# Slot count per round lowered from 24 to 16, with longer static loop heads and rebased semaphore counts in the general branch of the last layer

A Trainium2 kernel in raw Bass, reviewed for correctness before it was run.

## The reference

~~~python
import numpy as np
import jax
import jax.numpy as jnp
def _softmax(x, axis=-1):
    return jax.nn.softmax(x, axis=axis)
def _gelu(x):
    return jax.nn.gelu(x, approximate=True)
def _silu(x):
    return jax.nn.silu(x)
def _sigmoid(x):
    return jax.nn.sigmoid(x)
def _layernorm(x, axis=-1, eps=1e-05):
    m = jnp.mean(x, axis=axis, keepdims=True)
    v = jnp.var(x, axis=axis, keepdims=True)
    return (x - m) / jnp.sqrt(v + eps)
def _scatter_add(tgt, idx, src, axis=0):
    return tgt.at[idx].add(src)
def _segment_sum(src, seg, n):
    return jax.ops.segment_sum(src, seg, n)
kernel_name = 'mk_adj_preln_d4_adj_r2_0491ed'
def setup_inputs(seed: int=0):
    np.random.seed(seed)
    _w = jnp.asarray
    def _rec_inputs():
        import jax
        import jax.numpy as jnp
        _gk = jax.random.key(seed)
        x = -0.0005207 + 1.001 * jax.random.normal(jax.random.fold_in(_gk, 1), (64, 128, 128), jnp.float32)
        _a = jax.random.bernoulli(jax.random.fold_in(_gk, 2), 0.03125, (64, 128, 128))
        _a = jnp.logical_or(_a, jnp.swapaxes(_a, -1, -2))
        _a = jnp.logical_or(_a, jnp.eye(128, dtype=bool))
        _af = _a.astype(jnp.float32)
        _af = _af * jax.random.uniform(jax.random.fold_in(_gk, 3), (64, 128, 128), jnp.float32, 0.05, 1)
        adj = _af
        return (x, adj)
    x, adj = _rec_inputs()
    def _L0_gnn_setup():
        import jax, jax.numpy as jnp
        import numpy as np
        B, N, DIN, DOUT = (8, 1024, 128, 128)
        key = jax.random.key(seed)
        k1, k2, k3, k4 = jax.random.split(key, 4)
        x = jax.random.normal(k1, (B, N, DIN), dtype=jnp.float32)
        adj = jax.random.uniform(k2, (B, N, N), dtype=jnp.float32)
        W = jax.random.normal(k3, (DIN, DOUT), dtype=jnp.float32) / np.sqrt(DIN)
        b = jax.random.normal(k4, (DOUT,), dtype=jnp.float32) * 0.01
        return {'x': x, 'adj': adj, 'W': W, 'b': b}
    _L0_gnn_all = _L0_gnn_setup()
    _L0_gnn_in = {k: v for k, v in _L0_gnn_all.items() if k in ('W', 'b')}
    del _L0_gnn_all
    def _L1_gnn_setup():
        import jax, jax.numpy as jnp
        import numpy as np
        B, N, NAB, NF, NG = (8, 128, 128, 128, 64)
        CUTOFF = 5.0
        LN2 = float(np.log(2.0))
        def ssp(x):
            return jax.nn.softplus(x) - LN2
        key = jax.random.key(seed)
        ks = jax.random.split(key, 12)
        r = jax.random.normal(ks[0], (B, N, NAB), dtype=jnp.float32)
        e = jax.random.uniform(ks[1], (B, N, N), dtype=jnp.float32) * CUTOFF
        A = (jax.random.uniform(ks[2], (B, N, N)) < 0.3).astype(jnp.float32)
        s = 0.05
        W1 = jax.random.normal(ks[3], (NF, NG), dtype=jnp.float32) * s
        b1 = jnp.zeros((NF,), jnp.float32)
        W2 = jax.random.normal(ks[4], (NF, NF), dtype=jnp.float32) * s
        b2 = jnp.zeros((NF,), jnp.float32)
        Wa = jax.random.normal(ks[5], (NF, NAB), dtype=jnp.float32) * s
        Wd1 = jax.random.normal(ks[6], (NAB, NF), dtype=jnp.float32) * s
        bd1 = jnp.zeros((NAB,), jnp.float32)
        Wd2 = jax.random.normal(ks[7], (NAB, NAB), dtype=jnp.float32) * s
        bd2 = jnp.zeros((NAB,), jnp.float32)
        return {'r': r, 'e': e, 'A': A, 'W1': W1, 'b1': b1, 'W2': W2, 'b2': b2, 'Wa': Wa, 'Wd1': Wd1, 'bd1': bd1, 'Wd2': Wd2, 'bd2': bd2}
    _L1_gnn_all = _L1_gnn_setup()
    _L1_gnn_in = {k: v for k, v in _L1_gnn_all.items() if k in ('W1', 'b1', 'W2', 'b2', 'Wa', 'Wd1', 'bd1', 'Wd2', 'bd2')}
    del _L1_gnn_all
    def _L2_gnn_setup():
        import jax, jax.numpy as jnp
        import numpy as np
        B, N, H = (8, 1024, 128)
        key = jax.random.key(seed)
        ks = jax.random.split(key, 8)
        s = 1.0 / np.sqrt(H)
        return {'h': jax.random.normal(ks[0], (B, N, H), dtype=jnp.float32), 'A': jax.random.uniform(ks[1], (B, N, N), dtype=jnp.float32), 'W1': jax.random.normal(ks[2], (H, H), dtype=jnp.float32) * s, 'b1': jnp.zeros((H,), dtype=jnp.float32), 'W2': jax.random.normal(ks[3], (H, H), dtype=jnp.float32) * s, 'b2': jnp.zeros((H,), dtype=jnp.float32), 'W_ih': jax.random.normal(ks[4], (3 * H, H), dtype=jnp.float32) * s, 'W_hh': jax.random.normal(ks[5], (3 * H, H), dtype=jnp.float32) * s, 'b_ih': jnp.zeros((3 * H,), dtype=jnp.float32), 'b_hh': jnp.zeros((3 * H,), dtype=jnp.float32)}
    _L2_gnn_all = _L2_gnn_setup()
    _L2_gnn_in = {k: v for k, v in _L2_gnn_all.items() if k in ('W1', 'b1', 'W2', 'b2', 'W_ih', 'W_hh', 'b_ih', 'b_hh')}
    del _L2_gnn_all
    def _L3_gnn_setup():
        import jax, jax.numpy as jnp
        import numpy as np
        B, N, D, OUT = (4, 256, 128, 128)
        key = jax.random.key(seed)
        k1, k2, k3, k4 = jax.random.split(key, 4)
        x = jax.random.normal(k1, (B, N, D), dtype=jnp.float32)
        adj = (jax.random.uniform(k2, (B, N, N)) < 0.5).astype(jnp.float32)
        W = jax.random.normal(k3, (2 * D, OUT), dtype=jnp.float32) * (1.0 / np.sqrt(2 * D))
        b = jax.random.normal(k4, (OUT,), dtype=jnp.float32) * 0.01
        return {'x': x, 'adj': adj, 'W': W, 'b': b}
    _L3_gnn_all = _L3_gnn_setup()
    _L3_gnn_in = {k: v for k, v in _L3_gnn_all.items() if k in ('W', 'b')}
    del _L3_gnn_all
    return {'x': x, 'adj': adj, 'L0_gnn_W': _L0_gnn_in['W'], 'L0_gnn_b': _L0_gnn_in['b'], 'L1_gnn_W1': _L1_gnn_in['W1'], 'L1_gnn_b1': _L1_gnn_in['b1'], 'L1_gnn_W2': _L1_gnn_in['W2'], 'L1_gnn_b2': _L1_gnn_in['b2'], 'L1_gnn_Wa': _L1_gnn_in['Wa'], 'L1_gnn_Wd1': _L1_gnn_in['Wd1'], 'L1_gnn_bd1': _L1_gnn_in['bd1'], 'L1_gnn_Wd2': _L1_gnn_in['Wd2'], 'L1_gnn_bd2': _L1_gnn_in['bd2'], 'L2_gnn_W1': _L2_gnn_in['W1'], 'L2_gnn_b1': _L2_gnn_in['b1'], 'L2_gnn_W2': _L2_gnn_in['W2'], 'L2_gnn_b2': _L2_gnn_in['b2'], 'L2_gnn_W_ih': _L2_gnn_in['W_ih'], 'L2_gnn_W_hh': _L2_gnn_in['W_hh'], 'L2_gnn_b_ih': _L2_gnn_in['b_ih'], 'L2_gnn_b_hh': _L2_gnn_in['b_hh'], 'L3_gnn_W': _L3_gnn_in['W'], 'L3_gnn_b': _L3_gnn_in['b']}
def reference(x, adj, L0_gnn_W, L0_gnn_b, L1_gnn_W1, L1_gnn_b1, L1_gnn_W2, L1_gnn_b2, L1_gnn_Wa, L1_gnn_Wd1, L1_gnn_bd1, L1_gnn_Wd2, L1_gnn_bd2, L2_gnn_W1, L2_gnn_b1, L2_gnn_W2, L2_gnn_b2, L2_gnn_W_ih, L2_gnn_W_hh, L2_gnn_b_ih, L2_gnn_b_hh, L3_gnn_W, L3_gnn_b):
    import jax
    import jax.numpy as jnp
    def _L0_gnn_ref(x, adj, W, b):
        import jax, jax.numpy as jnp
        import numpy as np
        B, N, DIN, DOUT = (8, 1024, 128, 128)
        degree = jnp.sum(adj, axis=2)
        d_norm = 1.0 / jnp.sqrt(degree + 1e-08)
        adj_norm = d_norm[:, :, None] * adj * d_norm[:, None, :]
        support = jnp.einsum('bnm,bmd->bnd', adj_norm, x)
        return support @ W + b
    def _L1_gnn_ref(r, e, A, W1, b1, W2, b2, Wa, Wd1, bd1, Wd2, bd2):
        import jax, jax.numpy as jnp
        import numpy as np
        B, N, NAB, NF, NG = (8, 128, 128, 128, 64)
        CUTOFF = 5.0
        LN2 = float(np.log(2.0))
        def ssp(x):
            return jax.nn.softplus(x) - LN2
        offsets = jnp.linspace(0.0, CUTOFF, NG, dtype=jnp.float32)
        width = offsets[1] - offsets[0]
        coeff = -0.5 / (width * width)
        diff = e[:, :, :, None] - offsets
        g = jnp.exp(coeff * diff * diff)
        h = ssp(jnp.einsum('bijg,fg->bijf', g, W1) + b1)
        Wf = jnp.einsum('bijf,gf->bijg', h, W2) + b2
        rf = jnp.einsum('bjd,fd->bjf', r, Wa)
        Am = A[:, :, :, None]
        Wf = Wf * Am
        y = jnp.einsum('bjf,bijf->bif', rf, Wf * Am)
        y = ssp(jnp.einsum('bif,df->bid', y, Wd1) + bd1)
        y = jnp.einsum('bid,ed->bie', y, Wd2) + bd2
        return y
    def _L2_gnn_ref(h, A, W1, b1, W2, b2, W_ih, W_hh, b_ih, b_hh):
        import jax, jax.numpy as jnp
        import numpy as np
        B, N, H = (8, 1024, 128)
        m = jax.nn.relu(jnp.einsum('bnh,oh->bno', h, W1) + b1)
        m = jax.nn.relu(jnp.einsum('bnh,oh->bno', m, W2) + b2)
        msg = jax.nn.relu(jnp.einsum('bnm,bmh->bnh', A, m))
        gx = jnp.einsum('bnh,oh->bno', msg, W_ih) + b_ih
        gh = jnp.einsum('bnh,oh->bno', h, W_hh) + b_hh
        gx_r, gx_z, gx_n = jnp.split(gx, 3, axis=-1)
        gh_r, gh_z, gh_n = jnp.split(gh, 3, axis=-1)
        r = jax.nn.sigmoid(gx_r + gh_r)
        z = jax.nn.sigmoid(gx_z + gh_z)
        n = jnp.tanh(gx_n + r * gh_n)
        return (1.0 - z) * n + z * h
    def _L3_gnn_ref(x, adj, W, b):
        import jax, jax.numpy as jnp
        import numpy as np
        B, N, D, OUT = (4, 256, 128, 128)
        d = x.shape[-1]
        W1, W2 = (W[:d], W[d:])
        p = jnp.einsum('bnd,do->bno', x, W1 - W2)
        q = jnp.einsum('bnd,do->bno', x, W2)
        pre = p[:, :, None, :] + q[:, None, :, :] + b
        h = jax.nn.relu(pre) * adj[..., None]
        return jnp.max(h, axis=2)
    h = jnp.maximum(_layernorm(x, axis=-1), 0.0)
    x = x + _L0_gnn_ref(h, adj, L0_gnn_W, L0_gnn_b)
    h = jnp.maximum(_layernorm(x, axis=-1), 0.0)
    x = x + _L1_gnn_ref(h, adj, adj, L1_gnn_W1, L1_gnn_b1, L1_gnn_W2, L1_gnn_b2, L1_gnn_Wa, L1_gnn_Wd1, L1_gnn_bd1, L1_gnn_Wd2, L1_gnn_bd2)
    h = jnp.maximum(_layernorm(x, axis=-1), 0.0)
    x = x + _L2_gnn_ref(h, adj, L2_gnn_W1, L2_gnn_b1, L2_gnn_W2, L2_gnn_b2, L2_gnn_W_ih, L2_gnn_W_hh, L2_gnn_b_ih, L2_gnn_b_hh)
    h = jnp.maximum(_layernorm(x, axis=-1), 0.0)
    x = x + _L3_gnn_ref(h, adj, L3_gnn_W, L3_gnn_b)
    return x
_drawn_inputs = setup_inputs
def setup_inputs(seed=0):
    import zlib
    import numpy as np
    out = dict(_drawn_inputs(seed))
    spreads = {'L1_gnn_b1': (0.0, 0.8),
     'L1_gnn_b2': (0.0, 0.542),
     'L1_gnn_bd1': (0.0, 1.334),
     'L1_gnn_bd2': (0.0, 0.603),
     'L2_gnn_b1': (0.0, 0.69),
     'L2_gnn_b2': (0.0, 0.699),
     'L2_gnn_b_ih': (0.0, 1.492),
     'L2_gnn_b_hh': (0.0, 2.0)}
    factors = {'L0_gnn_b': 6.502,
     'L1_gnn_W1': 8.0,
     'L1_gnn_W2': 8.0,
     'L1_gnn_Wa': 3.624,
     'L1_gnn_Wd1': 3.511,
     'L3_gnn_b': 64.0,
     'L2_gnn_W_hh': 2.997}
    for name, (base, spread) in spreads.items():
        noise = np.random.default_rng([zlib.crc32(name.encode()), seed]).standard_normal(out[name].shape)
        drawn = base * np.exp(spread * noise) if base else spread * noise
        out[name] = jnp.asarray(drawn.astype(out[name].dtype))
    for name, factor in factors.items():
        out[name] = (out[name] * factor).astype(out[name].dtype)
    return out
~~~

## The kernel before

This version passed the check below.

Parts that the change does not touch are left out, as marked.

~~~python
from contextlib import ExitStack
import numpy as np
import concourse.bass as bass
from concourse import mybir
F32 = mybir.dt.float32
BF16 = mybir.dt.bfloat16
I32 = mybir.dt.int32
ALU = mybir.AluOpType
ACT = mybir.ActivationFunctionType
AX = mybir.AxisListType
B, N, D = 64, 128, 128
NG = 64
GB = 4
G = B // GB
GC = GB * D
NS = 24
NR = -(-N // NS)
CH = 8
NC = NS // CH
CC = CH * N
HC = CC // 2
STEPS = B * NC
UNROLL = 2 * NC
NBK = NS // 4
NO_SLOT = 200.0
CUTOFF = 5.0
WIDTH = np.float32(CUTOFF) / np.float32(NG - 1)
COEFF = float(np.float32(-0.5) / (WIDTH * WIDTH))
LN2 = float(np.log(2.0))
SOFT_MAX = 20.0
LN_EPS = 1e-5
DEG_EPS = 1e-8
WA, W1, W2, WD1, WD2, M1, M2, IH, HH = 0, 1, 2, 3, 4, 5, 6, 7, 10
NW = 13
def wait(eng, sem, value, base=0):
    if isinstance(value, int) and value <= 0:
        return
    eng.wait_ge(sem, value + base)
def wait_apart(eng, sem, value, base=0, passed=None):
    wait(eng, sem, value, base)
    eng.sem_inc(passed, 1)
def active(h, n):
    return not isinstance(h, int) or 0 <= h < n
def group_steps(eng, body, depth):
    head = 2 if depth < 2 else 4
    for t in range(head):
        body(t, t % 2)
    with eng.Fori(0, (G - head) // 2) as i:
        for u in range(2):
            body(i * 2 + (head + u), u)
    for t in range(G, G + depth):
        body(t, t % 2)
def chunk_steps(eng, step, depth):
    for k in range(UNROLL):
        step(0, k, k)
    with eng.Fori(1, STEPS // UNROLL) as m:
        for k in range(UNROLL):
            step(m, k, m * UNROLL + k)
    for k in range(depth):
        step(STEPS // UNROLL, k, STEPS + k)
def graph_steps(eng, body, depth):
    for t in range(2):
        body(t, t % 2)
    with eng.Fori(0, (B - 2) // 2) as i:
        for u in range(2):
            body(i * 2 + (2 + u), u)
    for t in range(B, B + depth):
        body(t, t % 2)
def build(nc, io):
    ctx = ExitStack()
    with ctx:
        def sb(name, shape, dt=F32):
            return ctx.enter_context(nc.sbuf_tensor(name, shape, dt))
        def sem(name):
            return ctx.enter_context(nc.semaphore(name))
        X = sb("X", [128, B * D])
        AT = sb("AT", [128, B * N])
        YR = sb("YR", [128, 2, B * N])
        Y, R = YR[:, 0, :], YR[:, 1, :]
        RANK = sb("RANK", [128, B * N], BF16)
        IOTA = sb("IOTA", [128, NS * N], BF16)
        WT = sb("WT", [128, NW, 128])
        W0 = sb("W0", [128, 128])
        W3 = sb("W3", [128, 2, 128])
        ident = sb("ident", [128, 128])
        identb = sb("identb", [128, 128], BF16)
        after = sb("after", [128, 128], BF16)
        ones = sb("ones", [128, NG])
        ROWB = sb("ROWB", [128, 4, 128])
        COLB = sb("COLB", [128, 16])
        STAT = sb("STAT", [128, 3, B])
        STATB = sb("STATB", [128, 2, GB * 8 + 16])
        ONE = sb("ONE", [1, 128])
        MX = sb("MX", [128, 24])
        FLAG = sb("FLAG", [1, 8], I32)
        WORK = sb("WORK", [128, 14000])
        PS = ctx.enter_context(nc.psum_tensor("PS", [128, 8 * 512], F32))
        acD = nc.dram_tensor("ac_slots", (NR, B, NS, N), F32, kind="Internal").ap()
        b1c, b2c, bd1c, m1c = (COLB[:, k:k + 1] for k in range(4))
        brz = COLB[:, 4:6]
        bin_, bhn = COLB[:, 6:7], COLB[:, 9:10]
        offc = COLB[:, 10:11]
        bih, bhh = COLB[:, 4:7], COLB[:, 7:10]
        DEG, LNS, LNB = STAT[:, 0, :], STAT[:, 1, :], STAT[:, 2, :]
        def bank(k, n=1):
            return PS[:, k * 512:(k + n) * 512]
        class Carve:
            def __init__(self):
                self.at = 0
            def __call__(self, words, dt=F32):
                a = WORK[:, self.at:self.at + words]
                self.at += words
                assert self.at <= 14000, self.at
                return a if dt == F32 else a.bitcast(dt)
        def gsl(t, k=GC):
            return bass.ds(t * k, k)
        def by4(ap):
            return ap.rearrange("p (b n) -> p b n", b=GB)
        s_passed = sem("wait_passed")
        s_phase = sem("phase")
        s_gen = sem("general_round")
# ... lines 122 to 168 left out
        s_l3 = {n: sem(f"l3_{n}") for n in ("ac0", "ac1", "act", "ac", "oh", "c1", "r1", "c2", "c3",
                                            "z", "acc", "fold", "x")}
        s_gl = {n: sem(f"l3g_{n}") for n in ("ac", "act", "acs", "sh", "oh", "c1", "r1", "c2", "c3", "z",
                                             "acc", "fold", "x")}
        s_out = sem("out_stored")
        s_flag = sem("flag_made")
        def leave(eng, n):
            eng.drain().then_inc(s_phase, 1)
            eng.wait_ge(s_phase, 5 * n)
        def leave_round(eng, r):
            eng.drain().then_inc(s_gen, 1)
            wait_apart(eng, s_gen, r * 5, passed=s_passed)
        c = Carve()
        NATW = c(NW * 128).rearrange("p (w n) -> p w n", w=NW)
        W3N = c(256).rearrange("p (w n) -> p w n", w=2)
        ROWN = c(512)
        MLN2 = c(128)
        ADJ = [c(GC), c(GC)]
        MASK = [c(GC // 2, BF16), c(GC // 2, BF16)]
        SUMW2 = c(1)
        PINF = c(64)
        c = Carve()
        HB = [c(GC), c(GC)]
        TB = [c(GC), c(GC)]
        XB = [c(GC), c(GC)]
        UB = [c(GC), c(GC)]
        VB = [c(GC), c(GC)]
        RZ = [c(2 * GC), c(2 * GC)]
        NB_ = [c(GC), c(GC)]
        c = Carve()
        OH = [c(CC // 2, BF16), c(CC // 2, BF16)]
        PA = [c(CC), c(CC)]
        PA2 = [c(CC), c(CC)]
        ZC = c(HC)
        GA = [c(HC), c(HC)]
        SP = [c(CC), c(CC)]
        GS = [c(CC), c(CC)]
        HS = c((CH + 2) * N).rearrange("p (s i) -> p s i", i=N)
        RF = [c(128), c(128)]
        c = Carve()
        OH3 = [c(NS * N // 2, BF16).rearrange("p (s i) -> p s i", i=N) for _ in range(2)]
        PARTS = [c(3 * D, BF16).rearrange("p (k w n) -> p k w n", k=3, w=2) for _ in range(2)]
        REM = [c(2 * D).rearrange("p (w n) -> p w n", w=2) for _ in range(2)]
        ACT_ = [c(N), c(N)]
        AC = [c(NS), c(NS)]
        ACC = [c(GC).rearrange("p (s o) -> p s o", o=D) for _ in range(2)]
        SHR = c(N // 2, BF16)
        SHV = c(1)
        def general_rounds(eng, one_round, last_dma=False):
            many = eng.value_load(FLAG[0:1, 0:1], min_val=0, max_val=1)
            with eng.If(many > 0):
                with eng.Fori(1, NR) as r:
                    one_round(r)
                    if last_dma:
                        wait_apart(eng, s_acd, (r + 1) * (16 * STEPS), passed=s_passed)
                    leave_round(eng, r)
        block = ctx.enter_context(nc.Block())
        @block.sync
        def _(sp):
# ... lines 228 to 232 left out
            for h in range(2):
                sp.dma_start(NATW[:, W1, h * NG:(h + 1) * NG], io["L1_gnn_W1"]).then_inc(s_w, 16)
            for k in range(3):
                sp.dma_start(NATW[:, IH + k, :], io["L2_gnn_W_ih"][k * 128:(k + 1) * 128, :]).then_inc(s_w, 16)
                sp.dma_start(NATW[:, HH + k, :], io["L2_gnn_W_hh"][k * 128:(k + 1) * 128, :]).then_inc(s_w, 16)
            sp.dma_start(W0[:, :], io["L0_gnn_W"]).then_inc(s_w, 16)
            for k in range(2):
                sp.dma_start(W3N[:, k, :], io["L3_gnn_W"][k * 128:(k + 1) * 128, :]).then_inc(s_w, 16)
            for k, n in enumerate(("L0_gnn_b", "L1_gnn_bd2", "L3_gnn_b", "L2_gnn_b2")):
                sp.dma_start(ROWN[0:1, k * 128:(k + 1) * 128],
                             io[n].rearrange("(a n) -> a n", a=1)).then_inc(s_w, 16)
            for k, n in enumerate(("L1_gnn_b1", "L1_gnn_b2", "L1_gnn_bd1", "L2_gnn_b1")):
                sp.dma_start(COLB[:, k:k + 1], io[n].rearrange("(p a) -> p a", a=1)).then_inc(s_w, 16)
            for k in range(3):
                for n, at in (("L2_gnn_b_ih", 4), ("L2_gnn_b_hh", 7)):
                    sp.dma_start(COLB[:, at + k:at + k + 1],
                                 io[n][k * 128:(k + 1) * 128].rearrange("(p a) -> p a", a=1)).then_inc(s_w, 16)
            def load_adj(t, u):
                if not active(t, G):
                    return
                wait(sp, s_deg, t - 1)
                wait(sp, s_tp, t - 1)
                sp.dma_start(by4(ADJ[u]), io["adj"][bass.ds(t * GB, GB), :, :]
                             .rearrange("b i j -> i b j")).then_inc(s_adj[u], 16)
            group_steps(sp, load_adj, 0)
            leave(sp, 1)
            leave(sp, 2)
            leave(sp, 3)
            def save_ac(r, base):
                def step(m, k, t):
                    h = t - 1
                    if not active(h, STEPS):
                        return
                    b, ch = m * 2 + (k - 1) // NC, (k - 1) % NC
                    wait(sp, s_zc, h + 1, base)
                    dst = acD[r] if isinstance(r, int) else acD[bass.ds(r, 1)].rearrange("a b s i -> (a b) s i")
                    dst = dst[bass.ds(b, 1) if not isinstance(b, int) else slice(b, b + 1),
                              ch * CH:(ch + 1) * CH, :]
                    sp.dma_start(dst.rearrange("a (h s) i -> (a h) (s i)", h=2),
                                 ZC[0:NG + 1:NG, :]).then_inc(s_acd, 16)
                return step
            chunk_steps(sp, save_ac(0, 0), 1)
            sp.wait_ge(s_acd, 16 * STEPS)
            leave(sp, 4)
            general_rounds(sp, lambda r: chunk_steps(sp, save_ac(r, r * STEPS), 1), last_dma=True)
            leave(sp, 5)
            leave(sp, 6)
            leave(sp, 7)
            leave(sp, 8)
            leave(sp, 9)
            many = sp.value_load(FLAG[0:1, 0:1], min_val=0, max_val=1)
            with sp.If(many > 0):
                with sp.Fori(0, B) as b:
                    with sp.Fori(0, NR) as r:
                        wait(sp, s_gl["act"], b * NR + r)
                        sp.dma_start(ACT_[0][0:NS, :], acD.rearrange("r b s i -> (r b) s i")[bass.ds(r * B + b, 1)]
                                     .rearrange("a s i -> (a s) i")).then_inc(s_gl["ac"], 16)
            with sp.Else():
                def load_ac(t, u):
                    if active(t, B):
                        wait(sp, s_l3["act"], t - 1)
                        src = acD[0][bass.ds(t, 1)] if not isinstance(t, int) else acD[0][t:t + 1]
                        sp.dma_start(ACT_[u][0:NS, :], src.rearrange("a s i -> (a s) i"))\
                          .then_inc(s_l3[f"ac{u}"], 16)
                graph_steps(sp, load_ac, 0)
            leave(sp, 10)
            for k in range(G):
                sp.dma_start(io["out"][k * GB:(k + 1) * GB].rearrange("b n d -> n b d"),
                             by4(X[:, k * GC:(k + 1) * GC])).then_inc(s_out, 16)
            sp.wait_ge(s_out, 16 * G)
        @block.gpsimd
        def _(pool):
            nc.gpsimd.memset(ident[:, :], 0.0).then_inc(s_gp, 1)
            nc.gpsimd.memset(identb[:, :], 0.0).then_inc(s_gp, 1)
            nc.gpsimd.memset(after[:, :], 0.0).then_inc(s_gp, 1)
            nc.gpsimd.memset(ones[:, :], 1.0).then_inc(s_gp, 1)
            nc.gpsimd.memset(MLN2[:, :], -LN2).then_inc(s_gp, 1)
            nc.gpsimd.memset(PINF[:, :], -0.5).then_inc(s_gp, 1)
            nc.gpsimd.memset(MX[:, :], 0.0).then_inc(s_gp, 1)
            nc.gpsimd.memset(COLB[:, 11:16], -0.5).then_inc(s_gp, 1)
            nc.gpsimd.memset(ONE[:, :], 1.0).then_inc(s_gp, 1)
            pool.wait_ge(s_gp, 9)
            nc.gpsimd.affine_select(out=ident[:, :], in_=ident[:, :], compare_op=ALU.not_equal, fill=1.0,
                                    base=0, pattern=[[-1, 128]], channel_multiplier=1).then_inc(s_gp, 1)
            nc.gpsimd.affine_select(out=identb[:, :], in_=identb[:, :], compare_op=ALU.not_equal, fill=1.0,
                                    base=0, pattern=[[-1, 128]], channel_multiplier=1).then_inc(s_gp, 1)
            nc.gpsimd.affine_select(out=after[:, :], in_=after[:, :], compare_op=ALU.is_ge, fill=1.0,
                                    base=0, pattern=[[1, 128]], channel_multiplier=-1).then_inc(s_gp, 1)
            nc.gpsimd.iota(IOTA[:, :].rearrange("p (s i) -> p s i", i=N), pattern=[[1, NS], [0, N]], base=0,
                           channel_multiplier=0, allow_small_or_imprecise_dtypes=True).then_inc(s_gp, 1)
            for h in range(2):
                pool.wait_ge(s_gp, 13 + h)
                nc.gpsimd.iota(offc[h * NG:(h + 1) * NG, :], pattern=[[0, 1]], base=0, channel_multiplier=1,
                               allow_small_or_imprecise_dtypes=True).then_inc(s_gp, 1)
            pool.wait_ge(s_gp, 15)
            pool.wait_ge(s_d0, 1)
            nc.gpsimd.tensor_tensor(DEG, DEG, PINF, ALU.pow).then_inc(s_d0, 1)
            leave(pool, 1)
            def ln_root(layer, add_bias=None):
                base = layer * G
                def step(t, u):
                    if active(t, G):
                        wait(pool, s_var, t + 1, base)
                        v = LNS[:, bass.ds(t * GB, GB)]
                        nc.gpsimd.tensor_tensor(v, v, COLB[:, 11:15], ALU.pow).then_inc(s_rs, 1)
                    if add_bias is not None:
                        add_bias(t, u)
                return step
            def xb0(t, u):
# ... lines 342 to 350 left out
            def weigh(base, rbase):
                def step(m, k, t):
# ... lines 353 to 360 left out
                    wait(pool, s_oh, t + 1, base)
                    wait_apart(pool, s_z, t - 1, base, passed=s_passed)
                    nc.gpsimd.tensor_tensor(pa, OH[u].rearrange("p (s i) -> p s i", i=N), at, ALU.mult)\
                      .then_inc(s_pa, 1)
# ... lines 365 to 400 left out
        def _(dve):
# ... lines 402 to 432 left out
            dve.wait_ge(s_flag, 1)
            nc.vector.tensor_scalar(FLAG[0:1, 0:1], MX[0:1, G:G + 1], float(NS) - 0.5, None, ALU.is_gt)\
              .then_inc(s_flag, 1)
            leave(dve, 1)
            def ln_stats(layer, t, u):
# ... lines 438 to 440 left out
                for q in range(GB):
                    nc.vector.bn_stats(st[:, q, :], X[:, bass.ds(t * GC + q * D, D)]).then_inc(s_bn, 1)
                wait_apart(dve, s_bn, t * (2 * GB + 1) + GB, layer * G * (2 * GB + 1), passed=s_passed)
                for q in range(GB):
                    nc.vector.bn_aggr(mv[:, q, :], st[:, q, :]).then_inc(s_bn, 1)
# ... lines 446 to 481 left out
            def edges1(base, general):
                def step(m, k, t):
# ... lines 484 to 499 left out
                    if active(e, STEPS):
# ... lines 501 to 512 left out
                        elif ech % 2 == 1:
                            src = HS[:, 0:CH + 1, :]
                        else:
                            src = HS[:, 1:CH + 2, :]
                        if ech == NC - 1 and not general:
                            dst = Y[:, gsl(eb, N)]
                        else:
                            dst = HS[:, 0 if ech % 2 == 0 else CH + 1, :]
                        nc.vector.reduce_sum(dst, src.rearrange("p s i -> p i s"), AX.X).then_inc(s_red, 1)
                        if ech == NC - 1 and general:
# ... lines 523 to 525 left out
                    if active(h, STEPS):
                        wait(dve, s_ln, h + 1, base)
                        nc.vector.scalar_tensor_tensor(SP[u], bank(2, 2), b1c, SP[u], ALU.add, ALU.max)\
                          .then_inc(s_sp, 1)
                return step
            chunk_steps(dve, edges1(0, False), 4)
            leave(dve, 4)
            many = dve.value_load(FLAG[0:1, 0:1], min_val=0, max_val=1)
            with dve.If(many > 0):
                with dve.Fori(1, NR) as r:
                    nc.vector.tensor_scalar(IOTA[:, :], IOTA[:, :], float(NS), None, ALU.add).then_inc(s_io, 1)
                    dve.wait_ge(s_io, r)
                    chunk_steps(dve, edges1(r * STEPS, True), 4)
                    leave_round(dve, r)
            leave(dve, 5)
            def nodes1(t, u):
                if active(t, G):
                    wait(dve, s_p5[0], t + 1)
                    wait(dve, s_p5[5], t - 1)
                    nc.vector.tensor_scalar(TB[u], bank(u), bd1c, SOFT_MAX, ALU.add, ALU.min).then_inc(s_p5[1], 1)
                h = t - 1
                if active(h, G):
                    v = 1 - u
                    wait(dve, s_p5[3], h + 1)
                    nc.vector.scalar_tensor_tensor(TB[v], bank(v), bd1c, TB[v], ALU.add, ALU.max)\
                      .then_inc(s_p5[4], 1)
                e = t - 2
                if active(e, G):
                    wait(dve, s_p5[5], e + 1)
                    wait(dve, s_p5[7], e + 1)
                    nc.vector.tensor_tensor(X[:, gsl(e)], bank(2 + u), XB[u], ALU.add).then_inc(s_p5[6], 1)
            group_steps(dve, nodes1, 2)
            leave(dve, 6)
            def norm2(t, u):
                if active(t, G):
                    ln_stats(2, t, u)
                    ln_shift(2, t)
            group_steps(dve, norm2, 0)
            leave(dve, 7)
            def gates(t, u):
                h = t - 1
                if active(t, G):
                    wait(dve, s_p8[2], t + 1)
                    wait(dve, s_p8[1], t + 1)
                    wait(dve, s_p8[5], t - 1)
                    nc.vector.scalar_tensor_tensor(VB[u], bank(3), bhn, RZ[u][:, 0:GC], ALU.add, ALU.mult)\
                      .then_inc(s_p8[3], 1)
                    wait(dve, s_p8[3], t + 1)
                    nc.vector.tensor_tensor(VB[u], VB[u], bank(2), ALU.add).then_inc(s_p8[4], 1)
                if active(h, G):
                    wait(dve, s_p8[9], h + 1)
                    nc.vector.tensor_tensor(X[:, gsl(h)], bank(4 + (1 - u)), X[:, gsl(h)], ALU.add)\
                      .then_inc(s_p8[10], 1)
            group_steps(dve, gates, 1)
            leave(dve, 8)
            def norm3(t, u):
                if active(t, G):
                    ln_stats(3, t, u)
                    ln_shift(3, t)
                h = t - 1
                if active(h, G):
                    wait(dve, s_p9[2], h + 1)
                    pq = bank(4 if u else 6, 2).rearrange("p (b w n) -> p b w n", b=GB, w=2)
                    nc.vector.tensor_tensor(by4(Y[:, gsl(h)]), pq[:, :, 0, :],
                                            ROWB[:, 2:3, :].to_broadcast([128, GB, 128]), ALU.add)\
                      .then_inc(s_p9[3], 1)
                    nc.vector.tensor_copy(by4(R[:, gsl(h)]), pq[:, :, 1, :]).then_inc(s_p9[4], 1)
            group_steps(dve, norm3, 1)
            leave(dve, 9)
            many = dve.value_load(FLAG[0:1, 0:1], min_val=0, max_val=1)
            with dve.If(many > 0):
                nc.vector.memset(SHV[:, :], -float(NS) * NR).then_inc(s_gl["sh"], 1)
                nc.vector.tensor_scalar(IOTA[:, :], IOTA[:, :], -float(NS) * (NR - 1), None, ALU.add)\
                  .then_inc(s_gl["sh"], 1)
                with dve.Fori(0, B) as b:
                    wait(dve, s_gl["sh"], b * (2 * NR + 1) + 2)
                    nc.vector.tensor_scalar(SHV[:, :], SHV[:, :], float(NS) * (NR + 1), None, ALU.add)\
                      .then_inc(s_gl["sh"], 1)
                    y2 = YR[:, :, gsl(b, 128)]
                    wait(dve, s_gl["x"], b)
                    wait(dve, s_gl["z"], b * NR * NBK)
                    nc.vector.tensor_copy(PARTS[0][:, 0], y2).then_inc(s_gl["c1"], 1)
                    wait(dve, s_gl["c1"], b + 1)
                    nc.vector.tensor_tensor(REM[0], y2, PARTS[0][:, 0], ALU.subtract).then_inc(s_gl["r1"], 1)
                    wait(dve, s_gl["r1"], b + 1)
                    nc.vector.tensor_copy(PARTS[0][:, 1], REM[0]).then_inc(s_gl["c2"], 1)
                    wait(dve, s_gl["c2"], b + 1)
                    nc.vector.tensor_tensor(PARTS[0][:, 2], REM[0], PARTS[0][:, 1], ALU.subtract)\
                      .then_inc(s_gl["c3"], 1)
                    nc.vector.memset(ACC[0], 0.0).then_inc(s_gl["fold"], 1)
                    with dve.Fori(0, NR) as r:
                        n = b * NR + r
                        wait(dve, s_gl["sh"], b * (2 * NR + 1) + r * 2 + 3)
                        nc.vector.tensor_scalar(SHV[:, :], SHV[:, :], -float(NS), None, ALU.add)\
                          .then_inc(s_gl["sh"], 1)
                        wait(dve, s_gl["sh"], b * (2 * NR + 1) + r * 2 + 4)
                        nc.vector.tensor_scalar(SHR[:, :], RANK[:, gsl(b, N)], SHV[:, 0:1], None, ALU.add)\
                          .then_inc(s_gl["sh"], 1)
                        wait(dve, s_gl["sh"], b * (2 * NR + 1) + r * 2 + 5)
                        wait(dve, s_gl["z"], n * NBK)
                        nc.vector.tensor_tensor(
                            OH3[0], SHR[:, :].rearrange("p (a i) -> p a i", a=1).to_broadcast([128, NS, N]),
                            IOTA[:, :].rearrange("p (s i) -> p s i", i=N), ALU.is_equal)\
                          .then_inc(s_gl["oh"], 1)
                        wait(dve, s_gl["act"], n + 1)
                        wait(dve, s_gl["acc"], n * NBK)
                        nc.vector.tensor_scalar(AC[0], bank(6)[:, 0:NS], 0.0, None, ALU.max)\
                          .then_inc(s_gl["acs"], 1)
                        wait(dve, s_gl["acs"], n + 1)
                        wait(dve, s_gl["fold"], b * 3 + 1)
                        for kb in range(NBK):
                            wait(dve, s_gl["z"], n * NBK + kb + 1)
                            wait(dve, s_gl["acc"], n * NBK + kb)
                            for q in range(4):
                                s = kb * 4 + q
                                last = nc.vector.scalar_tensor_tensor(
                                    ACC[0][:, q, :], bank(kb % 2)[:, q * D:(q + 1) * D], AC[0][:, s:s + 1],
                                    ACC[0][:, q, :], ALU.mult, ALU.max)
                            last.then_inc(s_gl["acc"], 1)
                    wait(dve, s_gl["acc"], (b + 1) * (NR * NBK))
                    nc.vector.tensor_tensor(ACC[0][:, 0:2, :], ACC[0][:, 0:2, :], ACC[0][:, 2:4, :], ALU.max)\
                      .then_inc(s_gl["fold"], 1)
                    wait(dve, s_gl["fold"], b * 3 + 2)
                    nc.vector.tensor_tensor(ACC[0][:, 0, :], ACC[0][:, 0, :], ACC[0][:, 1, :], ALU.max)\
                      .then_inc(s_gl["fold"], 1)
                    wait(dve, s_gl["fold"], b * 3 + 3)
                    nc.vector.tensor_tensor(X[:, gsl(b, D)], X[:, gsl(b, D)], ACC[0][:, 0, :], ALU.add)\
                      .then_inc(s_gl["x"], 1)
            with dve.Else():
                def edges3(t, u):
                    if active(t, B):
                        wait(dve, s_l3["z"], (t - 1) * NBK)
                        nc.vector.tensor_tensor(
                            OH3[u], RANK[:, gsl(t, N)].rearrange("p (a i) -> p a i", a=1)
                            .to_broadcast([128, NS, N]), IOTA[:, :].rearrange("p (s i) -> p s i", i=N),
                            ALU.is_equal).then_inc(s_l3["oh"], 1)
                        y2 = YR[:, :, gsl(t, 128)]
                        wait(dve, s_l3["c1"], t + 1)
                        wait(dve, s_l3["c2"], t - 1)
                        nc.vector.tensor_tensor(REM[u], y2, PARTS[u][:, 0], ALU.subtract).then_inc(s_l3["r1"], 1)
                        wait(dve, s_l3["act"], t + 1)
                        nc.vector.tensor_scalar(AC[u], bank(6 + u)[:, 0:NS], 0.0, None, ALU.max)\
                          .then_inc(s_l3["ac"], 1)
                        wait(dve, s_l3["c2"], t + 1)
                        nc.vector.tensor_tensor(PARTS[u][:, 2], REM[u], PARTS[u][:, 1], ALU.subtract)\
                          .then_inc(s_l3["c3"], 1)
                    h = t - 1
                    if active(h, B):
                        v = 1 - u
                        a = ACC[v]
                        wait(dve, s_l3["ac"], h + 1)
                        for kb in range(NBK):
                            wait(dve, s_l3["z"], h * NBK + kb + 1)
                            if kb:
                                wait(dve, s_l3["acc"], h * NBK + kb)
                            for q in range(4):
                                s = kb * 4 + q
                                z = bank(kb % 6)[:, q * D:(q + 1) * D]
                                if kb == 0:
                                    last = nc.vector.tensor_scalar(a[:, q, :], z, AC[v][:, s:s + 1], 0.0,
                                                                   ALU.mult, ALU.max)
                                else:
                                    last = nc.vector.scalar_tensor_tensor(
                                        a[:, q, :], z, AC[v][:, s:s + 1], a[:, q, :], ALU.mult, ALU.max)
                            last.then_inc(s_l3["acc"], 1)
                        wait(dve, s_l3["acc"], (h + 1) * NBK)
                        nc.vector.tensor_tensor(a[:, 0:2, :], a[:, 0:2, :], a[:, 2:4, :], ALU.max)\
                          .then_inc(s_l3["fold"], 1)
                        wait(dve, s_l3["fold"], h * 2 + 1)
                        nc.vector.tensor_tensor(a[:, 0, :], a[:, 0, :], a[:, 1, :], ALU.max)\
                          .then_inc(s_l3["fold"], 1)
                        wait(dve, s_l3["fold"], h * 2 + 2)
                        nc.vector.tensor_tensor(X[:, gsl(h, D)], X[:, gsl(h, D)], a[:, 0, :], ALU.add)\
                          .then_inc(s_l3["x"], 1)
# ... lines 700 to 702 left out
        def _(act):
# ... lines 704 to 827 left out
            many = act.value_load(FLAG[0:1, 0:1], min_val=0, max_val=1)
            with act.If(many > 0):
                act.nop()
            with act.Else():
                def parts(t, u):
                    if active(t, B):
                        wait(act, s_l3["z"], (t - 1) * NBK)
                        nc.scalar.copy(PARTS[u][:, 0], YR[:, :, gsl(t, 128)]).then_inc(s_l3["c1"], 1)
                        wait(act, s_l3["r1"], t + 1)
# ... lines 837 to 840 left out
        def _(pe):
# ... lines 842 to 989 left out
            leave(pe, 7)
            def gates(t, u):
                if active(t, G):
                    msg, ht = Y[:, gsl(t)], R[:, gsl(t)]
                    wait(pe, s_p8[2], t)
                    for k in range(2):
                        mm(bank(k), WT[:, IH + k, :], msg, start=True, stop=False)
                        last = mm(bank(k), WT[:, HH + k, :], ht, start=False, stop=True)
                    last.then_inc(s_p8[0], 1)
                    wait(pe, s_p8[4], t)
                    mm(bank(2), WT[:, IH + 2, :], msg, start=True, stop=True)
                    mm(bank(3), WT[:, HH + 2, :], ht, start=True, stop=True).then_inc(s_p8[1], 1)
                h = t - 1
                if active(h, G):
                    v = 1 - u
                    wait(pe, s_p8[8], h + 1)
                    wait(pe, s_p8[10], h - 1)
                    for q in range(GB):
                        last = nc.tensor.transpose(bank(4 + v)[:, q * N:(q + 1) * N],
                                                   UB[v][:, q * D:(q + 1) * D], ident[:, :])
                    last.then_inc(s_p8[9], 1)
            group_steps(pe, gates, 1)
            leave(pe, 8)
            def into3(t, u):
                h = t - 1
                if active(h, G):
                    v = 1 - u
                    wait(pe, s_h, h + 1, 3 * G)
                    wait(pe, s_p9[1], h - 1)
                    transpose_h(v, bank(v), s_p9[0], 1)
                    wait(pe, s_p9[1], h + 1)
                    wait(pe, s_p9[4], h - 1)
                    pq = bank(6 if v else 4, 2)
                    for q in range(GB):
                        last = mm(pq[:, q * 256:(q + 1) * 256], TB[v][:, q * N:(q + 1) * N], W3[:, :, :],
                                  start=(q % 2 == 0), stop=True, skip_group_check=True)
                    last.then_inc(s_p9[2], 1)
            group_steps(pe, into3, 1)
            leave(pe, 9)
            def slots(parts, oh, zb, kb):
                for k in range(3):
                    mm(zb, identb[:, :], parts[:, k, 0:1, :].to_broadcast([128, 4, D]), start=(k == 0), stop=True,
                       skip_group_check=True)
                for q in range(4):
                    for k in range(3):
                        last = mm(zb[:, q * D:(q + 1) * D], oh[:, kb * 4 + q, :], parts[:, k, 1, :],
                                  start=False, stop=True, skip_group_check=True)
                return last
            many = pe.value_load(FLAG[0:1, 0:1], min_val=0, max_val=1)
            with pe.If(many > 0):
                with pe.Fori(0, B) as b:
                    with pe.Fori(0, NR) as r:
                        n = b * NR + r
                        wait(pe, s_gl["ac"], n * 16 + 16)
                        wait_apart(pe, s_gl["acs"], n, passed=s_passed)
                        nc.tensor.transpose(bank(6)[:, 0:NS], ACT_[0][0:NS, :], ident[0:NS, 0:NS])\
                            .then_inc(s_gl["act"], 1)
                        wait(pe, s_gl["oh"], n + 1)
                        wait(pe, s_gl["c3"], b + 1)
                        for kb in range(NBK):
                            wait(pe, s_gl["acc"], n * NBK + max(kb - 1, 0))
                            slots(PARTS[0], OH3[0], bank(kb % 2), kb).then_inc(s_gl["z"], 1)
            with pe.Else():
                def edges3(t, u):
                    if active(t, B):
                        pe.wait_ge(s_l3[f"ac{u}"], (t - u) * 8 + 16)
                        wait_apart(pe, s_l3["ac"], t - 1, passed=s_passed)
                        nc.tensor.transpose(bank(6 + u)[:, 0:NS], ACT_[u][0:NS, :], ident[0:NS, 0:NS])\
                            .then_inc(s_l3["act"], 1)
                    h = t - 1
                    if active(h, B):
                        v = 1 - u
                        wait(pe, s_l3["oh"], h + 1)
                        wait(pe, s_l3["c3"], h + 1)
                        for kb in range(NBK):
                            wait(pe, s_l3["acc"], (h - 1) * NBK + kb + 1)
                            slots(PARTS[v], OH3[v], bank(kb), kb).then_inc(s_l3["z"], 1)
                graph_steps(pe, edges3, 1)
            leave(pe, 10)
_INS = ['x', 'adj', 'L0_gnn_W', 'L0_gnn_b', 'L1_gnn_W1', 'L1_gnn_b1', 'L1_gnn_W2', 'L1_gnn_b2', 'L1_gnn_Wa',
        'L1_gnn_Wd1', 'L1_gnn_bd1', 'L1_gnn_Wd2', 'L1_gnn_bd2', 'L2_gnn_W1', 'L2_gnn_b1', 'L2_gnn_W2',
        'L2_gnn_b2', 'L2_gnn_W_ih', 'L2_gnn_W_hh', 'L2_gnn_b_ih', 'L2_gnn_b_hh', 'L3_gnn_W', 'L3_gnn_b']
def kernel(**inputs):
    import concourse.bacc as bacc
    from concourse.bass_utils import run_bass_kernel_spmd
    nc = bacc.Bacc("TRN2", target_bir_lowering=False, num_devices=1, dynamic_dma_scratch_size=1024)
    arrays, io = {}, {}
    for name in _INS:
        a = np.ascontiguousarray(inputs[name])
        arrays[name + "_dram"] = a
        io[name] = nc.dram_tensor(name + "_dram", a.shape, mybir.dt.from_np(a.dtype), kind="ExternalInput").ap()
    io["out"] = nc.dram_tensor("out_dram", (B, N, D), F32, kind="ExternalOutput").ap()
    build(nc, io)
    r = run_bass_kernel_spmd(nc, [arrays], core_ids=[0])
    return r.results[0]["out_dram"]
~~~

## The change

The change narrows the neighbour-slot window to 16, so each edge-layer round does less work and rows with more neighbours go through the general multi-round branch. In that branch the semaphores `act`, `acs`, `z` and `acc` get one initial increment and every wait on them moves up by one, so no loop trip waits for zero. The loop helpers peel four trips instead of two for the same reason. A wait on `x` that the other waits already cover is dropped.

~~~diff
--- before.py
+++ after.py
@@ -12,9 +12,9 @@
 NG = 64
 GB = 4
 G = B // GB
 GC = GB * D
-NS = 24
+NS = 16
 NR = -(-N // NS)
 CH = 8
 NC = NS // CH
 CC = CH * N
@@ -41,9 +41,9 @@
     eng.sem_inc(passed, 1)
 def active(h, n):
     return not isinstance(h, int) or 0 <= h < n
 def group_steps(eng, body, depth):
-    head = 2 if depth < 2 else 4
+    head = 4
     for t in range(head):
         body(t, t % 2)
     with eng.Fori(0, (G - head) // 2) as i:
         for u in range(2):
@@ -58,13 +58,13 @@
             step(m, k, m * UNROLL + k)
     for k in range(depth):
         step(STEPS // UNROLL, k, STEPS + k)
 def graph_steps(eng, body, depth):
-    for t in range(2):
+    for t in range(4):
         body(t, t % 2)
-    with eng.Fori(0, (B - 2) // 2) as i:
+    with eng.Fori(0, (B - 4) // 2) as i:
         for u in range(2):
-            body(i * 2 + (2 + u), u)
+            body(i * 2 + (4 + u), u)
     for t in range(B, B + depth):
         body(t, t % 2)
 def build(nc, io):
     ctx = ExitStack()
@@ -283,9 +283,9 @@
             many = sp.value_load(FLAG[0:1, 0:1], min_val=0, max_val=1)
             with sp.If(many > 0):
                 with sp.Fori(0, B) as b:
                     with sp.Fori(0, NR) as r:
-                        wait(sp, s_gl["act"], b * NR + r)
+                        wait(sp, s_gl["act"], b * NR + r + 1)
                         sp.dma_start(ACT_[0][0:NS, :], acD.rearrange("r b s i -> (r b) s i")[bass.ds(r * B + b, 1)]
                                      .rearrange("a s i -> (a s) i")).then_inc(s_gl["ac"], 16)
             with sp.Else():
                 def load_ac(t, u):
@@ -593,18 +593,19 @@
             group_steps(dve, norm3, 1)
             leave(dve, 9)
             many = dve.value_load(FLAG[0:1, 0:1], min_val=0, max_val=1)
             with dve.If(many > 0):
+                for n in ("act", "acs", "z", "acc"):
+                    dve.sem_inc(s_gl[n], 1)
                 nc.vector.memset(SHV[:, :], -float(NS) * NR).then_inc(s_gl["sh"], 1)
                 nc.vector.tensor_scalar(IOTA[:, :], IOTA[:, :], -float(NS) * (NR - 1), None, ALU.add)\
                   .then_inc(s_gl["sh"], 1)
                 with dve.Fori(0, B) as b:
                     wait(dve, s_gl["sh"], b * (2 * NR + 1) + 2)
                     nc.vector.tensor_scalar(SHV[:, :], SHV[:, :], float(NS) * (NR + 1), None, ALU.add)\
                       .then_inc(s_gl["sh"], 1)
                     y2 = YR[:, :, gsl(b, 128)]
-                    wait(dve, s_gl["x"], b)
-                    wait(dve, s_gl["z"], b * NR * NBK)
+                    wait(dve, s_gl["z"], b * (NR * NBK) + 1)
                     nc.vector.tensor_copy(PARTS[0][:, 0], y2).then_inc(s_gl["c1"], 1)
                     wait(dve, s_gl["c1"], b + 1)
                     nc.vector.tensor_tensor(REM[0], y2, PARTS[0][:, 0], ALU.subtract).then_inc(s_gl["r1"], 1)
                     wait(dve, s_gl["r1"], b + 1)
@@ -621,29 +622,29 @@
                         wait(dve, s_gl["sh"], b * (2 * NR + 1) + r * 2 + 4)
                         nc.vector.tensor_scalar(SHR[:, :], RANK[:, gsl(b, N)], SHV[:, 0:1], None, ALU.add)\
                           .then_inc(s_gl["sh"], 1)
                         wait(dve, s_gl["sh"], b * (2 * NR + 1) + r * 2 + 5)
-                        wait(dve, s_gl["z"], n * NBK)
+                        wait(dve, s_gl["z"], n * NBK + 1)
                         nc.vector.tensor_tensor(
                             OH3[0], SHR[:, :].rearrange("p (a i) -> p a i", a=1).to_broadcast([128, NS, N]),
                             IOTA[:, :].rearrange("p (s i) -> p s i", i=N), ALU.is_equal)\
                           .then_inc(s_gl["oh"], 1)
-                        wait(dve, s_gl["act"], n + 1)
-                        wait(dve, s_gl["acc"], n * NBK)
+                        wait(dve, s_gl["act"], n + 2)
+                        wait(dve, s_gl["acc"], n * NBK + 1)
                         nc.vector.tensor_scalar(AC[0], bank(6)[:, 0:NS], 0.0, None, ALU.max)\
                           .then_inc(s_gl["acs"], 1)
-                        wait(dve, s_gl["acs"], n + 1)
+                        wait(dve, s_gl["acs"], n + 2)
                         wait(dve, s_gl["fold"], b * 3 + 1)
                         for kb in range(NBK):
-                            wait(dve, s_gl["z"], n * NBK + kb + 1)
-                            wait(dve, s_gl["acc"], n * NBK + kb)
+                            wait(dve, s_gl["z"], n * NBK + kb + 2)
+                            wait(dve, s_gl["acc"], n * NBK + kb + 1)
                             for q in range(4):
                                 s = kb * 4 + q
                                 last = nc.vector.scalar_tensor_tensor(
                                     ACC[0][:, q, :], bank(kb % 2)[:, q * D:(q + 1) * D], AC[0][:, s:s + 1],
                                     ACC[0][:, q, :], ALU.mult, ALU.max)
                             last.then_inc(s_gl["acc"], 1)
-                    wait(dve, s_gl["acc"], (b + 1) * (NR * NBK))
+                    wait(dve, s_gl["acc"], (b + 1) * (NR * NBK) + 1)
                     nc.vector.tensor_tensor(ACC[0][:, 0:2, :], ACC[0][:, 0:2, :], ACC[0][:, 2:4, :], ALU.max)\
                       .then_inc(s_gl["fold"], 1)
                     wait(dve, s_gl["fold"], b * 3 + 2)
                     nc.vector.tensor_tensor(ACC[0][:, 0, :], ACC[0][:, 0, :], ACC[0][:, 1, :], ALU.max)\
@@ -1040,15 +1041,15 @@
                 with pe.Fori(0, B) as b:
                     with pe.Fori(0, NR) as r:
                         n = b * NR + r
                         wait(pe, s_gl["ac"], n * 16 + 16)
-                        wait_apart(pe, s_gl["acs"], n, passed=s_passed)
+                        wait_apart(pe, s_gl["acs"], n + 1, passed=s_passed)
                         nc.tensor.transpose(bank(6)[:, 0:NS], ACT_[0][0:NS, :], ident[0:NS, 0:NS])\
                             .then_inc(s_gl["act"], 1)
                         wait(pe, s_gl["oh"], n + 1)
                         wait(pe, s_gl["c3"], b + 1)
                         for kb in range(NBK):
-                            wait(pe, s_gl["acc"], n * NBK + max(kb - 1, 0))
+                            wait(pe, s_gl["acc"], n * NBK + max(kb - 1, 0) + 1)
                             slots(PARTS[0], OH3[0], bank(kb % 2), kb).then_inc(s_gl["z"], 1)
             with pe.Else():
                 def edges3(t, u):
                     if active(t, B):
~~~

## The check

The check is the build for the chip, then a run in the instruction-level simulator with its race detector on. The run must end, and the outputs must be finite and agree with the reference within bounds. The ways it can end:

A. it passes
B. a data race: two accesses to the same memory (SBUF, PSUM or DRAM) that nothing orders, a PSUM bank conflict among them
C. a semaphore race: a wait that different increments can meet, or an increment or clear that is not ordered with a wait and can change what the wait sees
D. deadlock or hang: instructions wait on each other for ever, whether the build finds the cycle, the simulator stops, or the run times out
E. NaN or inf turns up in an output or on the way
F. wrong values: finite, but they differ from the reference by more than the check allows
G. a read of memory that was never written or still holds another tile's data, or an access out of bounds
H. the build refuses the kernel: no space, an operand or instruction that the hardware rules do not allow, or a check of the builder such as low-precision accumulation
I. the chip stops the program with an error

## The review, before the run

**Which branch runs.** An off-diagonal entry is nonzero with probability 1-(31/32)^2 = 0.0615. A row therefore has about 8.8 neighbours with the diagonal, with a deviation near 2.7. Over 8192 rows the maximum is about 20 to 22, which fits 24 slots. About 0.5% of rows, some 40 of them, exceed 16. `FLAG` tests `float(NS) - 0.5`, so it becomes 1 and every `If(many > 0)` is taken. The earlier check most likely ran only the `Else` side. The general code now runs with NR = 8, NC = 2, STEPS = 128, UNROLL = 4 and NBK = 4.

**Loop heads.** G = 16 gives 6 double trips after a head of 4, and B = 64 gives 30. Both cover every index. `chunk_steps` with depth 4 still fits UNROLL = 4, since t-4 is 0 at the first loop trip. `save_ac` maps k = 0 to graph 2m-1, chunk 1, which is right.

**Rebased semaphores, with n = b*NR + r.**
- `act`: SP waits n+1, meaning n transposes are done and `ACT_[0]` is free. DVE waits n+2. PE's first increment follows SP's DMA, which waited for DVE's seed, so the two incrementing engines are ordered.
- `acs`: PE waits n+1 before it overwrites bank 6. DVE waits n+2 after its own copy.
- `z`: DVE waits n*NBK+1 before rewriting `OH3[0]` and n*NBK+kb+2 before reading a bank. PE's first `z` follows its wait on `oh`, which DVE raises after the seed.
- `acc`: PE waits n*NBK+max(kb-1,0)+1. At kb = 2 this requires the kb = 0 reads of the same bank to be done. At kb = 0 and 1 the whole previous round is done.

No cycle appears: seed, DMA, transpose, copy, matmuls and accumulation each wait only on earlier work. Final counts (`z` 2049, `ac` 8192) are ordinary.

**Dropped wait on `x`.** The `memset` of `ACC[0]` follows the previous `X` add on the same engine, with waits on the later `c1` and `r1` in between. The Trainium skill ("DVE: scalar operands, raw-bit mode, write accounting and state across instructions") calls the DVE queue one in-order queue. The fast branch reuses `ACC[v]` on the same footing.

**PSUM.** Banks 0 and 1 alternate and bank 6 is separate. Each bank's first matmul carries `start=(k == 0)` and the others accumulate. This is safe.

**Space and dtypes.** The buffers shrink. `IOTA` reaches at most 127, exact in bf16, and subtracting NS*(NR-1) restores 0 to 15 after layer 1.

**The shift `SHV`, which deserves the least trust.** It starts at `-float(NS) * NR` = -128. Each graph adds `float(NS) * (NR + 1)` = 144, and each of 8 rounds subtracts 16.
- Graph 0: -128+144 = 16, so rounds use 0, -16, …, -112. This is correct.
- Graph 1: -112+144 = 32, so rounds use 16, 0, …, -96. Round 0 should use 0.

The net change per graph is 144-128 = +16, so graph b runs with every round shifted by 16b. `AC[0]` still comes from `acD` at `r * B + b`, unshifted.

In graph 1, round 0 has real adjacency values but an all-zero one-hot, because rank+16 never equals 0 to 15. The slot value is then p+bias without q. Round 1 gathers ranks 0 to 15 but multiplies them by the adjacency of ranks 16 to 31, mostly zero. From graph 8 on no round matches any rank. `NO_SLOT` = 200 cannot match in any round either.

The last layer therefore yields about max relu(p+b)*adj instead of max relu(p+q+b)*adj for 63 of 64 graphs. q is of order 0.5, so the errors are finite and large. A returning shift needs an initial -NS*(NR-1) and a step of NS*NR. The waits on `sh` count correctly (2NR+1 per graph) and do not touch this arithmetic.

**Left open.** The general rounds of layer 1 are partly not shown. They add some risk of a race, a hang or a long run.

Chances: A 4%, B 5%, C 6%, D 7%, E 1%, F 74%, G 1%, H 1%, I 1%.

Forecast: F.

## The result

The version gave wrong values.

~~~text
output 0 (64, 128, 128): relative error 3.651e-02 (under 2e-2 is asked for); farthest at (53, 126, 20): 10.497834205627441 for 12.391424179077148
~~~

## The repair

A later version passed the same check. Against the failing version:

~~~diff
--- before.py
+++ after.py
@@ -590,24 +590,24 @@
                                             ROWB[:, 2:3, :].to_broadcast([128, GB, 128]), ALU.add)\
                       .then_inc(s_p9[3], 1)
                     nc.vector.tensor_copy(by4(R[:, gsl(h)]), pq[:, :, 1, :]).then_inc(s_p9[4], 1)
             group_steps(dve, norm3, 1)
             leave(dve, 9)
             many = dve.value_load(FLAG[0:1, 0:1], min_val=0, max_val=1)
             with dve.If(many > 0):
                 for n in ("act", "acs", "z", "acc"):
                     dve.sem_inc(s_gl[n], 1)
-                nc.vector.memset(SHV[:, :], -float(NS) * NR).then_inc(s_gl["sh"], 1)
+                nc.vector.memset(SHV[:, :], -float(NS) * (NR - 1)).then_inc(s_gl["sh"], 1)
                 nc.vector.tensor_scalar(IOTA[:, :], IOTA[:, :], -float(NS) * (NR - 1), None, ALU.add)\
                   .then_inc(s_gl["sh"], 1)
                 with dve.Fori(0, B) as b:
                     wait(dve, s_gl["sh"], b * (2 * NR + 1) + 2)
-                    nc.vector.tensor_scalar(SHV[:, :], SHV[:, :], float(NS) * (NR + 1), None, ALU.add)\
+                    nc.vector.tensor_scalar(SHV[:, :], SHV[:, :], float(NS) * NR, None, ALU.add)\
                       .then_inc(s_gl["sh"], 1)
                     y2 = YR[:, :, gsl(b, 128)]
                     wait(dve, s_gl["z"], b * (NR * NBK) + 1)
                     nc.vector.tensor_copy(PARTS[0][:, 0], y2).then_inc(s_gl["c1"], 1)
                     wait(dve, s_gl["c1"], b + 1)
                     nc.vector.tensor_tensor(REM[0], y2, PARTS[0][:, 0], ALU.subtract).then_inc(s_gl["r1"], 1)
                     wait(dve, s_gl["r1"], b + 1)
                     nc.vector.tensor_copy(PARTS[0][:, 1], REM[0]).then_inc(s_gl["c2"], 1)
                     wait(dve, s_gl["c2"], b + 1)
~~~

## Which parts matter

Each of these was run through the same check:

- only the part of the repair at lines 599 to 599 (from `nc.vector.memset(SHV[:, :], -float(NS) * NR).then_inc(s_gl["sh"], 1)`) of the failing version: gave wrong values, as before
- only the part of the repair at lines 604 to 604 (from `nc.vector.tensor_scalar(SHV[:, :], SHV[:, :], float(NS) * (NR + 1), No`) of the failing version: gave wrong values, as before

## Why

**The fault.** `SHV` is the shift added to `RANK` so that round r of the last layer's general branch matches ranks 16r to 16r+15 against `IOTA` values 0 to 15. It must therefore be -16r in round r of every graph.

It is set by `memset(SHV[:, :], -float(NS) * NR)`, raised once per graph by `float(NS) * (NR + 1)`, and lowered by `float(NS)` before each round is used. With NS = 16 and NR = 8 these are -128, +144 and eight times -16.

Graph 0 starts its rounds from 16 and uses 0, -16, …, -112, which is right. Each graph then nets 144 - 128 = +16, so graph b uses 16b - 16r.

**How the message follows.** The adjacency column still comes from `acD` at `r * B + b`, which does not drift. From graph 1 on, the one-hot and the adjacency belong to different rank windows. From graph 8 on, the smallest shifted rank is 16b - 112, at least 16, so `OH3[0]` is all zero.

The slot value is then `Y` alone, p plus bias, without the neighbour's q. The farthest element lies in graph 53, where the smallest shift is 848 - 112 = 736 and no rank can match. There 10.497834205627441 stands for 12.391424179077148, which fits a lost positive q. Everything stays finite: `ACC[0]` starts at zero, and `Y`, `AC[0]` and the residual in `X` are finite whatever the shift is.

**What exposed it.** The wrong lines also stand in the version before, inside `dve.If(many > 0)`. With NS = 24 and NR = 6 they drift by +24 per graph. That version passed, so its rows almost surely all fitted and it took the `Else` side.

With NS = 16 the branch is taken. The repair edits only lines under that `If`, and it turned failure into a pass.

**The repair.** It starts at `-float(NS) * (NR - 1)` = -112 and steps by `float(NS) * NR` = 128. Round r sees -112 + 128 - 16(r + 1) = -16r, and the graph ends at -112 again. This cures the arithmetic.

Both lines are needed, and the runs of parts agree:
- With only the initial value changed, graph b uses 16b + 16 - 16r. Even graph 0 is off, and the drift remains.
- With only the step changed, every graph uses -16 - 16r. There is no drift, but each one-hot is one window ahead of its adjacency.

The repair leaves the rebased waits, the `sem_inc` seeds, the dropped wait on `x` and the peeled loop heads as they were. The repaired version passed with them, so they are not the cause.

**Not settled.** No run prints `FLAG` or `SHV`. How the relative error of 3.651e-02 splits among graphs is not shown.

## On a chip

The harm on a chip would be the same: the drift is plain fp32 arithmetic in the program, so the last layer would give finite wrong numbers, and nothing in the kernel would report them. This rests on the code; no chip run is shown.

## The review in hindsight

The review was right in both letter and cause. Two steps decided it. The first was noticing that NS = 16 makes some rows overflow, so `FLAG` sends the run into code that the earlier pass had probably never executed. That turned unchanged lines into suspects.

The second was carrying `SHV` past the first graph: "The net change per graph is 144-128 = +16, so graph b runs with every round shifted by 16b." Graph 0 alone looks correct, so a trace that stopped there would have cleared the lines. The review also stated the returning form, "an initial -NS*(NR-1) and a step of NS*NR", which is the repair exactly. Its claim that no round matches from graph 8 on agrees with the farthest error lying in graph 53.

It gave the size of q as "of order 0.5" without working it out. The farthest element differs by about 1.9, which does not change the conclusion.

## What to carry to other kernels

When a change to a size constant can flip a data-dependent branch, review the newly reached branch as new code, including its unchanged lines; an earlier pass shows at most that a side that did not run could be built, not what it computes. For any value carried across an outer loop, add up its net change over one full trip and check that the next trip begins from the value it needs; here `SHV` had to return to its start. Tracing the first trip alone would have cleared this fault. When start and step are both wrong, fix them together: each half of this repair, run alone, still gave wrong values.
